# A change to a kernel

A Trainium2 kernel in raw Bass. Each change is traced through the code before it is run; then its result is given, and at the end why.

## The inputs

From the reference program:

~~~python
kernel_name = 'mk_macaron_d1_jaxref_r4_38c966'
~~~

The reference program's inputs, by name, type and shape:

~~~text
L0_attn_x: float32 [4, 512, 512]
L0_attn_w_in: float32 [2560, 512]
L0_attn_w_out: float32 [512, 512]
L0_ffn_switch_w: float32 [8, 262144]
L0_ffn_switch_b: float32 [8]
L0_ffn_w1: float32 [8, 32, 32]
L0_ffn_b1: float32 [8, 32]
L0_ffn_w2: float32 [8, 32, 32]
L0_ffn_b2: float32 [8, 32]
L0_ffn_w3: float32 [512, 512]
L0_ffn_b3: float32 [512]
~~~

## The kernel

This version passes the check below. Parts that the changes do not touch are left out, as marked.

~~~python
from contextlib import ExitStack
import concourse.bass as bass
from concourse import mybir
P = 128
ALU = mybir.AluOpType
ACT = mybir.ActivationFunctionType
AX = mybir.AxisListType
F32 = mybir.dt.float32
F32R = mybir.dt.float32r
BF16 = mybir.dt.bfloat16
B, S, D = 4, 512, 512
NT = S // P
KC = D // P
E, TOPK = 8, 2
HD = 32
HPC = P // HD
CHUNK = 64
ROLES = 5
GUARD = 1e-6
LN_EPS = 1e-5
RMS_EPS = 1.1920928955078125e-07
A_MIN, A_MAX = 0.6, 0.9995
TAKEN = -3e38
FB = HD + 1
JOB_Q, JOB_A, JOB_K, JOB_V, JOB_G = range(ROLES)
IN_JOBS = ROLES * KC
H_JOBS = TOPK * KC
class Steps:
    def __init__(self, eng, sem):
        self.eng, self.sem, self.base, self.n = eng, sem, 0, 0
    def mark(self, ins):
        self.n += 1
        ins.then_inc(self.sem, 1)
        return self.base + self.n
    def wait(self, value):
        self.eng.wait_ge(self.sem, value)
    def do(self, ins):
        self.wait(self.mark(ins))
def macaron_kernel(nc, x, w_in, w_out, switch_w, switch_b, w1, b1, w2, b2, w3, b3, out):
    x2_dram = nc.dram_tensor("x2_dram", (B, S, D), F32).ap()
    with ExitStack() as ctx:
        def sb(name, shape, dt=F32, into=ctx):
            return into.enter_context(nc.sbuf_tensor(name, shape, dt))
        def sem(name):
            return ctx.enter_context(nc.semaphore(name))
# ... lines 46 to 66 left out
        x1 = sb("x1", [P, NT, D])
# ... lines 68 to 73 left out
            xl = sb("xl", [P, KC, S], F32R, into=region)
# ... lines 75 to 107 left out
        x1p = sb("x1p", [P, NT, D])
# ... lines 109 to 119 left out
        stats = sb("stats", [P, NT, 6])
# ... lines 121 to 124 left out
        neg_half = sb("neg_half", [P, NT * HPC])
# ... lines 126 to 137 left out
        fence = sb("fence", [P, 1])
# ... lines 139 to 147 left out
        def is_late(f):
            return isinstance(f, int) and f >= B
        def ffn_set(f):
            return (late1 if f % 2 else late0) if is_late(f) else ffn0
        def xt_slot(f, c):
            return c if is_late(f) else c % 2
        def ffn_input(f):
            if isinstance(f, int) and f > B:
                return ((xa1, s_xa1, 16), (x1p, s_xa2, 16), (xa, s_xa, 16 * (B + 2)))[f - B - 1]
            return xa, s_xa, 16 * (f + 1)
        def hid_set(f, c):
            return hid1 if is_late(f) and c % 2 else hid0
        banks = [ctx.enter_context(nc.psum_tensor(f"bank{i}", [P, 512], F32)) for i in range(8)]
        in_bank = banks[0:4]
        t_bank = banks[4:6]
        o_bank = banks[6:8]
        s_small = sem("s_small")
        s_xr = [sem(f"s_xr{i}") for i in range(2)]
        SW_PARTS = [1, 1, 4, 4]
# ... lines 167 to 193 left out
        s_h = sem("s_h")
        s_gelu = sem("s_gelu")
        s_hh = sem("s_hh")
        s_hl = sem("s_hl")
        s_ob = sem("s_ob")
        s_obf = sem("s_obf")
        s_zh = sem("s_zh")
        s_zl = sem("s_zl")
# ... lines 202 to 204 left out
        s_t2 = sem("s_t2")
        s_t2a = sem("s_t2a")
        s_t2v = sem("s_t2v")
        s_in = sem("s_in")
        s_ina = sem("s_ina")
# ... lines 210 to 225 left out
        FIRST = ["O0", "O1", "O2", "O3", "W0", "W1", "W2", "W3"]
        ROW = ["A0", "A1", "O0", "O1", "O2", "A2", "O3", "W0", "W1", "W2", "W3", "A3"]
        row_base = len(FIRST)
        last_base = row_base + (B - 1) * len(ROW)
        late_base = last_base + NT
        def job_first(name):
            return FIRST.index(name)
        def job_row(b, name):
            return b * len(ROW) + (row_base + ROW.index(name))
        def job_last(name):
            return last_base + int(name[1])
        def job_late(f, name):
            n, r = int(name[1]), f - B
            if name[0] == "O":
                return late_base + (n if r == 0 else KC + 8 * (r - 1) + 2 * n + 1)
            return late_base + KC + (8 * r + 2 * n if r < B - 1 else 8 * (B - 1) + n)
        EVENTS = [(0, t, 0, B) for t in range(NT)]
        EVENTS += [(1, 0, 0, B - 1), (1, 1, 0, B - 1), (1, 0, B - 1, B), (1, 1, B - 1, B),
                   (1, 2, 0, B - 1), (1, 2, B - 1, B), (1, 3, 0, B - 1), (1, 3, B - 1, B)]
        def event(phase, t, whole):
            return 1 + max(n for n, (p, u, lo, hi) in enumerate(EVENTS) if (p, u) == (phase, t)
                           and (whole or lo == 0))
        def mm3(pe, res, a_hi, a_lo, b_hi, b_lo, start, stop):
            pe.matmul(res, a_hi, b_hi, start=start, stop=False)
            pe.matmul(res, a_hi, b_lo, start=False, stop=False)
            return pe.matmul(res, a_lo, b_hi, start=False, stop=stop)
        block = ctx.enter_context(nc.Block())
        @block.sync
        def _(sp):
            def row_of(src, f):
                return src[f].rearrange("(t p) d -> p t d", p=P)
            def chunk_load(src, t, rows):
                dst = xa if t % 2 == 0 else x1p
                sp.dma_start(dst[:, 0:rows], src[0:rows, t * P:(t + 1) * P, :].rearrange("b p d -> p b d")
                             ).then_inc(s_xr[t % 2], 16)
            def weight_load(t):
                n = E * D // SW_PARTS[t]
                src = switch_w[:, t].rearrange("p d e c -> p (d e c)")
                dst = route_w[:, t].rearrange("p d e c -> p (d e c)")
                for i in range(SW_PARTS[t]):
                    sp.dma_start(dst[:, i * n:(i + 1) * n], src[:, i * n:(i + 1) * n]).then_inc(s_sw[t][i], 16)
            def table_loads():
                for n, (w, bias) in enumerate(((w1, b1), (w2, b2))):
                    sp.dma_start(tab[n][:, 0:HD, :], w.partition_broadcast(HPC)).then_inc(s_small, 16)
                    sp.dma_start(tab[n][:, HD, :], bias.partition_broadcast(HPC)).then_inc(s_small, 16)
                sp.dma_start(b3_half[:], b3.partition_broadcast(P)).then_inc(s_small, 16)
                sp.dma_start(sw_bias[:], switch_b.partition_broadcast(P)).then_inc(s_small, 16)
# ... lines 273 to 290 left out
            def store_x2(b, t, src, job):
                sp.wait_ge(s_obf, job + 1)
                sp.dma_start(x2_dram[b, t * P:(t + 1) * P, :], src[:, t, :]).then_inc(s_x2, 16)
            with sp.Fori(0, B - 1) as b:
                sp.wait_ge(s_obf, b * len(ROW) + row_base)
                sp.dma_start(xa[:], row_of(x, b + 1)).then_inc(s_xa, 16)
                for t in range(NT):
                    store_x2(b, t, x1p, job_row(b, f"A{t}"))
            sp.wait_ge(s_x2, 16 * NT * (B - 1))
            sp.wait_ge(s_obf, last_base)
            chunk_load(x2_dram, 0, B - 1)
            chunk_load(x2_dram, 1, B - 1)
# ... lines 303 to 311 left out
            for t in range(NT):
                store_x2(B - 1, t, x1, job_last(f"A{t}"))
            sp.wait_ge(s_rn, event(1, 2, False))
            sp.dma_start(xa[:], row_of(x2_dram, 0)).then_inc(s_xa, 16)
            sp.wait_ge(s_rm, 2 * NT)
            sp.dma_start(xa1[:], row_of(x2_dram, 1)).then_inc(s_xa1, 16)
            sp.dma_start(x1p[:], row_of(x2_dram, 2)).then_inc(s_xa2, 16)
            for f in range(B, 2 * B):
                for t in range(NT):
                    sp.wait_ge(s_obf, job_late(f, f"W{t}") + 1)
                    sp.dma_start(out[f - B, t * P:(t + 1) * P, :], x1[:, t, :]).then_inc(s_out[t], 16)
                if f == B:
                    sp.wait_ge(s_x2, 16 * NT * B)
# ... lines 325 to 328 left out
        def _(pe):
            def route(phase):
                if phase == 1:
                    pe.wait_ge(s_obf, late_base - 1)
                for t in range(NT):
                    pe.wait_ge(s_rn, event(phase, t, True))
                    xn = xnw if t % 2 == 0 else xnr
                    for d in range(D // HD):
                        if d % (D // HD // SW_PARTS[t]) == 0:
                            pe.wait_ge(s_sw[t][d // (D // HD // SW_PARTS[t])], 16 * (phase + 1))
                        mm = pe.matmul(o_bank[0][:, 0:E * HD], xn[:, d * P:(d + 1) * P],
                                       route_w[:, t, d],
                                       start=(t == 0 and d == 0), stop=(t == NT - 1 and d == D // HD - 1))
                    mm.then_inc(s_rm, 1)
            def logits(phase):
                if phase == 1:
                    pe.wait_ge(s_obf, late_base)
                pe.wait_ge(s_mix, phase + 1)
                pe.matmul(o_bank[1][:, 0:B * E], ones[:], lmix[:].rearrange("p b e -> p (b e)"),
                          start=True, stop=True).then_inc(s_lg, 1)
            def t1(f, c, after_row, after_ffn):
                if c == 0:
                    pe.wait_ge(s_xn, NT * (f + 1))
                if c >= 2:
                    pe.wait_ge(s_t1e, KC * f + c - 1)
                elif after_row is not None:
                    pe.wait_ge(s_mse if c == 0 else s_qn, KC * (after_row + 1))
                elif after_ffn:
                    pe.wait_ge(s_t1e, KC * f - 1 + c)
                for t in range(NT):
                    tp = pe.transpose(t_bank[c % 2][:, t * P:(t + 1) * P],
                                      xnw[:, t * D + c * P:t * D + (c + 1) * P], ident[:])
                tp.then_inc(s_t1, 1)
            def hidden(f, c, after_row, after_ffn):
                use = ffn_set(f)
                if c == 0:
                    pe.wait_ge(s_sel[0], f + 1)
                pe.wait_ge(s_t1e, KC * f + c + 1)
                pe.wait_ge(s_xtl, KC * f + c + 1)
                for k in range(TOPK):
                    j = TOPK * c + k
                    if j >= 4:
                        pe.wait_ge(s_gelu, H_JOBS * f + j - 3)
                    elif after_row is not None:
                        pe.wait_ge(s_ina, IN_JOBS * after_row + 17 + j)
                        if j == 2:
                            pe.wait_ge(s_u, KC * (after_row + 1))
                    elif after_ffn:
                        pe.wait_ge(s_gelu, H_JOBS * f - 3 + j)
                    mm3(pe, in_bank[j % 4][:], use["w_hi"][0][:, k, :], use["w_lo"][0][:, k, :],
                        use["xt_hi"][:, xt_slot(f, c), :], use["xt_lo"][:, xt_slot(f, c), :], True, True).then_inc(s_h, 1)
            def bank_free(job, first=False):
                if not first:
                    pe.wait_ge(s_obf, job - 1)
            def experts_out(f, c, job, first=False):
                use = ffn_set(f)
                if c == 0:
                    pe.wait_ge(s_sel[1], f + 1)
                bank_free(job, first)
                _, hi, lo = hid_set(f, c)
                bank = o_bank[job_bank(job)]
                for k in range(TOPK):
                    pe.wait_ge(s_hl, H_JOBS * f + TOPK * c + k + 1)
                    mm = mm3(pe, bank[:], use["w_hi"][1][:, k, :], use["w_lo"][1][:, k, :], hi[:, k, :],
                             lo[:, k, :], k == 0, k == TOPK - 1)
                mm.then_inc(s_ob, 1)
            def project(t, job, a_hi, a_lo, w_hi, w_lo, chunks=range(KC), chunk_wait=lambda k: None):
                if chunks[0] == 0:
                    bank_free(job)
                tok = slice(t * P, (t + 1) * P)
                bank = o_bank[job_bank(job)]
                for k in chunks:
                    chunk_wait(k)
                    mm = mm3(pe, bank[:], a_hi[:, k, tok], a_lo[:, k, tok], w_hi[:, k, :], w_lo[:, k, :],
                             k == 0, k == KC - 1)
                if chunks[-1] == KC - 1:
                    mm.then_inc(s_ob, 1)
            def w3_tile(f, t, job):
                use = ffn_set(f)
                def z_ready(k):
                    if t == 0:
                        pe.wait_ge(s_zh, KC * f + k + 1)
                        pe.wait_ge(s_zl, KC * f + k + 1)
                project(t, job, use["z_hi"], use["z_lo"], w3_hi, w3_lo, chunk_wait=z_ready)
            def out_tile(b, t, job, chunks=range(KC)):
                if t == 0:
                    pe.wait_ge(s_yh, KC * b + chunks[-1] + 1)
                    pe.wait_ge(s_yl, KC * b + chunks[-1] + 1)
                project(t, job, y_hi, y_lo, wo_hi, wo_lo, chunks)
            def t2(b, t):
                pe.wait_ge(s_xn1, NT * b + t + 1)
                if t >= 2:
                    pe.wait_ge(s_t2a, NT * b + t - 1)
                    pe.wait_ge(s_t2v, NT * b + t - 1)
                for c in range(KC):
                    tp = pe.transpose(t_bank[t % 2][:, c * P:(c + 1) * P],
                                      xnw[:, t * D + c * P:t * D + (c + 1) * P], ident[:])
                tp.then_inc(s_t2, 1)
            def in_part(b, first):
                pe.wait_ge(s_t2a, NT * (b + 1))
                pe.wait_ge(s_t2v, NT * (b + 1))
                for c in range(KC):
                    if first:
                        pe.wait_ge(s_whi, 3 + c)
                        if c < 3:
                            pe.wait_ge(s_wlo, 1 + c)
                        else:
                            pe.wait_ge(s_wlp, 3)
                    for r in range(ROLES):
                        j = ROLES * c + r
                        bank = in_bank[j % 4]
                        if j < 4:
                            pe.wait_ge(s_gelu, H_JOBS * b + 5 + j)
                        else:
                            pe.wait_ge(s_ina, IN_JOBS * b + j - 3)
                            if (j - 4) % ROLES == JOB_V:
                                pe.wait_ge(s_u, KC * b + (j - 4) // ROLES + 1)
                        for k in range(KC):
                            pe.matmul(bank[:], win_hi[:, c, r, k, :], xh[:, k, :], start=(k == 0), stop=False)
                            pe.matmul(bank[:], win_hi[:, c, r, k, :], xl[:, k, :], start=False, stop=False)
                        for k in range(KC):
                            mm = pe.matmul(bank[:], win_lo[:, c, r, k, :], xbf[:, k, :], start=False,
                                           stop=(k == KC - 1))
                        mm.then_inc(s_in, 1)
                        if r == JOB_A:
                            pe.wait_ge(s_sq, KC * b + c + 1)
                            if c >= 1:
                                pe.wait_ge(s_mse, KC * b + c)
                            for t in range(NT):
                                mm = pe.matmul(t_bank[0][:, t * HPC:(t + 1) * HPC], q_sq[:, t * P:(t + 1) * P],
                                               head_of[:], start=True, stop=True)
                            mm.then_inc(s_ms, 1)
                        if r == (JOB_V if c == KC - 1 else JOB_G):
                            pe.wait_ge(s_rsw, KC * b + c + 1)
                            if c >= 1:
                                pe.wait_ge(s_qn, KC * b + c)
                            for t in range(NT):
                                mm = pe.transpose(t_bank[1][:, t * P:(t + 1) * P],
                                                  rs_wide[:, t].rearrange("p j c -> p (j c)"), ident[:])
                            mm.then_inc(s_rst, 1)
            def job_bank(job):
                return job_parity[0]
            job_parity = [0]
            def run(parity, fn, *args, **part):
                job_parity[0] = parity % 2
                fn(*args, **part)
            def row_end(b):
                f = b + 1
                def do(name, **part):
                    job, parity = job_row(b, name), row_base + ROW.index(name)
                    n = int(name[1])
                    if name[0] == "O":
                        run(parity, experts_out, f, n, job)
                    elif name[0] == "W":
                        run(parity, w3_tile, f, n, job)
                    else:
                        run(parity, out_tile, b, n, job, **part)
                for c in range(KC):
                    t1(f, c, b, False)
                    if c in (1, 2):
                        do(f"A{c - 1}", chunks=range(KC - 1))
                hidden(f, 0, b, False)
                hidden(f, 1, b, False)
                for name in ("A0", "A1"):
                    do(name, chunks=range(KC - 1, KC))
                do("O0")
                hidden(f, 2, b, False)
                do("O1")
                hidden(f, 3, b, False)
                for name in ROW[ROW.index("O2"):]:
                    if name == "W3":
                        t2(f, 0)
                    if name == "A3":
                        t2(f, 1)
                        t2(f, 2)
                    do(name)
                t2(f, 3)
            pe.wait_ge(s_pc, 1)
            route(0)
            for c in range(KC):
                t1(0, c, None, False)
            logits(0)
            hidden(0, 0, None, False)
            hidden(0, 1, None, False)
            for c in range(KC):
                run(c, experts_out, 0, c, job_first(f"O{c}"), c < 2)
                if c < 2:
                    hidden(0, c + 2, None, False)
            pe.wait_ge(s_whi, 1)
            pe.wait_ge(s_wlp, 1)
            for t in range(NT):
                if t == 3:
                    t2(0, 0)
                run(t, w3_tile, 0, t, job_first(f"W{t}"))
            for t in range(1, NT):
                t2(0, t)
            in_part(0, True)
            row_end(0)
            with pe.Fori(1, B - 1) as b:
                in_part(b, False)
                row_end(b)
            in_part(B - 1, False)
            for chunks in (range(KC - 1), range(KC - 1, KC)):
                for t in range(2):
                    run(last_base + t, out_tile, B - 1, t, job_last(f"A{t}"), chunks)
            for t in range(2, NT):
                run(last_base + t, out_tile, B - 1, t, job_last(f"A{t}"))
            route(1)
            for c in range(KC):
                t1(B, c, B - 1, False)
            logits(1)
            hidden(B, 0, B - 1, False)
            hidden(B, 1, B - 1, False)
            for f in range(B, 2 * B):
                for c in range(KC):
                    if f > B:
                        job = job_late(f - 1, f"W{c}")
                        run(job, w3_tile, f - 1, c, job)
                    run(job_late(f, f"O{c}"), experts_out, f, c, job_late(f, f"O{c}"))
                    if c < 2:
                        hidden(f, c + 2, B - 1, f > B)
                    if f + 1 < 2 * B:
                        if c in (1, 2):
                            t1(f + 1, 2 * c - 2, None, True)
                            t1(f + 1, 2 * c - 1, None, True)
                        if c == 3:
                            hidden(f + 1, 0, None, True)
                            hidden(f + 1, 1, None, True)
            for t in range(NT):
                job = job_late(2 * B - 1, f"W{t}")
                run(job, w3_tile, 2 * B - 1, t, job)
        @block.scalar
        def _(act):
            def route_exp(phase):
                act.wait_ge(s_sh, phase + 1)
                act.activation(probs[:], lg[:], ACT.Exp).then_inc(s_exp, 1)
            def t1_out(f, c):
                use = ffn_set(f)
                act.wait_ge(s_t1, KC * f + c + 1)
                if is_late(f) and f > B + 1:
                    if c == 0:
                        act.wait_ge(s_zl, KC * (f - 1))
                        act.wait_ge(s_h, H_JOBS * (f - 1))
                elif c == 0 and not (isinstance(f, int) and f in (0, B + 1)):
                    act.wait_ge(s_zl, KC * f)
                act.activation(use["xt"][:, c, :], t_bank[c % 2][:], ACT.Copy)
                act.activation(use["xt_hi"][:, xt_slot(f, c), :], t_bank[c % 2][:], ACT.Copy).then_inc(s_t1e, 1)
            def gelu(f, c):
                for k in range(TOPK):
                    act.wait_ge(s_h, H_JOBS * f + TOPK * c + k + 1)
                    if is_late(f) or not (isinstance(f, int) and f == 0 and c == 0):
                        bufs = 2 if is_late(f) else 1
                        act.wait_ge(s_hl, H_JOBS * f + TOPK * (c - bufs) + k + 1)
                    act.activation(hid_set(f, c)[0][:, k, :], in_bank[(TOPK * c + k) % 4][:], ACT.Gelu,
                                   bias=ffn_set(f)["sel"][0][:, k, HD:FB]).then_inc(s_gelu, 1)
            def hidden_hi(f, c, read_job):
                src, hi, _ = hid_set(f, c)
                if read_job is not None:
                    act.wait_ge(s_ob, read_job + 1)
                for k in range(TOPK):
                    act.wait_ge(s_gelu, H_JOBS * f + TOPK * c + k + 1)
                    act.activation(hi[:, k, :], src[:, k, :], ACT.Copy).then_inc(s_hh, 1)
            def z_out(f, c, job):
                act.wait_ge(s_obf, job + 1)
                if is_late(f) and f >= B + 2 and c == 0:
                    act.wait_ge(s_ob, job_late(f - 2, "W3") + 1)
                use = ffn_set(f)
                act.activation(use["z_hi"][:, c, :], use["xt"][:, c, :], ACT.Copy).then_inc(s_zh, 1)
            def ffn(f, job, begun=lambda: None, between=lambda: None):
                t1_out(f, 0)
                t1_out(f, 1)
                begun()
                gelu(f, 0)
                t1_out(f, 2)
                gelu(f, 1)
                t1_out(f, 3)
                between()
                gelu(f, 2)
                z_out(f, 0, job("O0"))
                gelu(f, 3)
                for c in range(1, KC):
                    z_out(f, c, job(f"O{c}"))
            def t2_out(b):
                for t in range(NT):
                    act.wait_ge(s_t2, NT * b + t + 1)
                    src = t_bank[t % 2][:].rearrange("p (c s) -> p c s", c=KC)
                    cols = slice(t * P, (t + 1) * P)
                    act.activation(xh[:, :, cols], src, ACT.Copy)
                    act.activation(xbf[:, :, cols], src, ACT.Copy).then_inc(s_t2a, 1)
            def y_out(b, c):
                act.wait_ge(s_y, KC * b + c + 1)
                act.activation(y_hi[:, c, :], yt[:], ACT.Copy).then_inc(s_yh, 1)
            def group(b, c):
                def bank(r):
                    act.wait_ge(s_in, IN_JOBS * b + ROLES * c + r + 1)
                    return in_bank[(ROLES * c + r) % 4][:]
                src = bank(JOB_Q)
                if c >= 1:
                    act.wait_ge(s_ms, KC * b + c)
                act.activation(q_sq[:], src, ACT.Square).then_inc(s_sq, 1)
                if c >= 1:
                    act.wait_ge(s_qm, KC * b + c)
                act.activation(qt[:], src, ACT.Copy).then_inc(s_ina, 1)
                src = bank(JOB_A)
                act.activation(decay[:], src, ACT.Sigmoid, bias=two[:]).then_inc(s_ina, 1)
                act.wait_ge(s_ms, KC * b + c + 1)
                if c >= 1:
                    act.wait_ge(s_rs, KC * b + c)
                act.activation(ms[:], t_bank[0][:, 0:NT * HPC], ACT.Identity, scale=1.0 / HD,
                               bias=rms_eps[:]).then_inc(s_mse, 1)
                src = bank(JOB_K)
                act.activation(kt[:], src, ACT.Tanh).then_inc(s_ina, 1)
                src = bank(JOB_V)
                if c >= 1:
                    act.wait_ge(s_y, KC * b + c)
                    y_out(b, c - 1)
                act.activation(vt[:], src, ACT.Copy).then_inc(s_ina, 1)
                src = bank(JOB_G)
                act.activation(gt[:], src, ACT.Sigmoid).then_inc(s_ina, 1)
            def attention(b):
                for c in range(KC):
                    group(b, c)
            def split_hi(i, dst, src):
                act.wait_ge(s_raw[i], 16)
                act.activation(dst, src, ACT.Copy).then_inc(s_whi, 1)
            def split_in(g):
                split_hi(2 + g, win_hi[:, g].rearrange("p r k n -> p (r k n)"), raw[:, (g + 2) % 3, :])
            def begun():
                w3_raw = raw[:, 0, 0:KC * D]
                act.wait_ge(s_raw[0], 16)
                act.activation(w3_raw, w3_raw, ACT.Copy, scale=0.5).then_inc(s_w3h, 1)
                route_exp(0)
                act.wait_ge(s_w3h, 1)
                split_hi(0, w3_hi[:].rearrange("p k n -> p (k n)"), w3_raw)
                split_hi(1, wo_hi[:].rearrange("p k n -> p (k n)"), raw[:, 1, 0:KC * D])
            act.wait_ge(s_small, 16 * 6)
            act.activation(b3_half[:], b3_half[:], ACT.Copy, scale=0.5).then_inc(s_b3, 1)
            act.wait_ge(s_pc, 1)
            ffn(0, job_first, begun, lambda: split_in(0))
            split_in(1)
            split_in(2)
            t2_out(0)
            split_in(3)
            act.wait_ge(s_wlo, 3)
            act.wait_ge(s_wlp, 3)
            with act.Fori(0, B - 1) as b:
                attention(b)
                ffn(b + 1, lambda name: job_row(b, name), lambda: y_out(b, KC - 1))
                t2_out(b + 1)
            attention(B - 1)
            y_out(B - 1, KC - 1)
            for c in range(KC):
                t1_out(B, c)
            route_exp(1)
            for c in range(2):
                gelu(B, c)
                hidden_hi(B, c, None)
            for f in range(B, 2 * B):
                for c in range(KC):
                    z_out(f, c, job_late(f, f"O{c}"))
                    if f + 1 < 2 * B:
                        if c in (1, 2):
                            t1_out(f + 1, 2 * c - 2)
                            t1_out(f + 1, 2 * c - 1)
# ... lines 693 to 700 left out
        def _(pool):
            own = Steps(pool, s_po)
            for ap, value in ((ident, 0.0), (diag, 0.0), (head_of, 1.0), (neg_half, -0.5), (two, 2.0), (ones, 1.0),
                              (rms_eps, RMS_EPS)):
                own.mark(pool.memset(ap[:], value))
            for e in range(E):
                own.mark(pool.memset(rank[:, e:e + 1], float(E - e)))
            own.wait(own.n)
            own.mark(pool.affine_select(out=ident[:], in_=ident[:], compare_op=ALU.not_equal, fill=1.0, base=0,
                                        pattern=[[-1, P]], channel_multiplier=1))
            for j in range(HPC):
# ... lines 712 to 717 left out
            def route_rstd(n):
                _, t, lo, hi = EVENTS[n]
                pool.wait_ge(s_rv, n + 1)
                pool.tensor_tensor(rstd[:, lo:hi, t], mv[:, lo:hi, t, 1], neg_half[:, 0:hi - lo],
                                   ALU.pow).then_inc(s_rp, 1)
            def xt_split(f, c):
                pool.wait_ge(s_t1e, KC * f + c + 1)
                if c >= 2 and not is_late(f):
                    pool.wait_ge(s_h, H_JOBS * f + TOPK * (c - 1))
                use, slot = ffn_set(f), xt_slot(f, c)
                pool.tensor_tensor(use["xt_lo"][:, slot, :], use["xt"][:, c, :], use["xt_hi"][:, slot, :],
                                   ALU.subtract).then_inc(s_xtl, 1)
            def z_split(f, c):
                use = ffn_set(f)
                pool.wait_ge(s_zh, KC * f + c + 1)
                pool.tensor_tensor(use["z_lo"][:, c, :], use["xt"][:, c, :], use["z_hi"][:, c, :],
                                   ALU.subtract).then_inc(s_zl, 1)
            def residual_bias(f, t):
                ap = ffn_input(f)[0][:, t, :]
                pool.wait_ge(s_xn, NT * f + t + 1)
                pool.tensor_tensor(ap, ap, b3_half[:], ALU.add).then_inc(s_xb, 1)
            def ffn(f):
                for c in range(KC):
                    xt_split(f, c)
                for c in range(KC):
                    z_split(f, c)
            def ln_rstd(b):
                for t in range(NT):
                    pool.wait_ge(s_v1, NT * b + t + 1)
                    pool.tensor_tensor(rstd1[:, t:t + 1], mv1[:, t, 1:2], neg_half[:, 0:1],
                                       ALU.pow).then_inc(s_p1, 1)
            def group(b, c):
                pool.wait_ge(s_mse, KC * b + c + 1)
                if c >= 1:
                    pool.wait_ge(s_rsw, KC * b + c)
                pool.tensor_tensor(rs[:], ms[:], neg_half[:], ALU.pow).then_inc(s_rs, 1)
                pool.wait_ge(s_rs, KC * b + c + 1)
                if c >= 1:
                    pool.wait_ge(s_rst, KC * b + c)
                pool.tensor_tensor(rs_wide[:].rearrange("p t j c -> p (t j) c"),
                                   rs[:].unsqueeze(2).to_broadcast([P, NT * HPC, HD]),
                                   ones[:, 0:1].unsqueeze(2).to_broadcast([P, NT * HPC, HD]),
                                   ALU.mult).then_inc(s_rsw, 1)
                pool.wait_ge(s_ina, IN_JOBS * b + ROLES * c + JOB_G + 1)
                pool.tensor_tensor(gv[:], gt[:], vt[:], ALU.mult).then_inc(s_gv, 1)
                pool.wait_ge(s_gv, KC * b + c + 1)
                pool.tensor_tensor(vt[:], vt[:], gv[:], ALU.subtract).then_inc(s_w, 1)
            def split_lo(i, dst, src, hi):
                pool.wait_ge(s_whi, i + 1)
                pool.tensor_tensor(dst, src, hi, ALU.subtract).then_inc(s_wlp, 1)
# ... lines 768 to 809 left out
        def _(ve):
            own = Steps(ve, s_ve)
            def route_event(n):
                phase, t, lo, hi = EVENTS[n]
                slot = xa if t % 2 == 0 else x1p
                xn = xnw if t % 2 == 0 else xnr
                if lo == 0:
                    ve.wait_ge(s_xr[t % 2], 16 * (2 * phase + t // 2 + 1))
                def src(b):
                    return x1[:, t, :] if lo > 0 else slot[:, b, :]
                for b in range(lo, hi):
                    m = own.mark(ve.bn_stats(stats[:, b, :], src(b)))
                own.wait(m)
                for b in range(lo, hi):
                    m = own.mark(ve.bn_aggr(mv[:, b, t, :], stats[:, b, :]))
                own.wait(m)
                ve.tensor_scalar(mv[:, lo:hi, t, 1], mv[:, lo:hi, t, 1], LN_EPS, None, ALU.add).then_inc(s_rv, 1)
                ve.wait_ge(s_rp, n + 1)
# ... lines 828 to 834 left out
            def choose(phase):
                def over_e(ap):
                    return ap.unsqueeze(2).to_broadcast([P, B, E])
# ... lines 838 to 848 left out
                for k, of in enumerate((lg, lg2)):
                    own.do(ve.tensor_reduce(red[:], of[:], AX.X, ALU.max))
                    ins = ve.tensor_tensor(of[:], of[:], over_e(red[:]), ALU.subtract)
                    if k == 0:
                        ins.then_inc(s_sh, 1)
                        ve.wait_ge(s_sh, phase + 1)
                    else:
                        own.do(ins)
                    own.do(ve.scalar_tensor_tensor(out=eq[:], in0=of[:], scalar=0.0, in1=rank_b,
# ... lines 858 to 863 left out
            def gate(phase):
                ve.wait_ge(s_exp, phase + 1)
                own.do(ve.tensor_reduce(red[:], probs[:], AX.X, ALU.add))
                own.do(ve.reciprocal(red[:], red[:]))
                own.do(ve.tensor_tensor(probs[:], probs[:], red[:].unsqueeze(2).to_broadcast([P, B, E]), ALU.mult))
                for k in range(TOPK):
                    m = own.mark(ve.tensor_tensor(pick_g[:, :, k, :], pick[:, :, k, :], probs[:], ALU.mult))
                own.wait(m)
            def select(row, f, n):
                use = ffn_set(f)
                prod, w_diag, choice = use["prod"], use["w_diag"], (pick, pick_g)[n]
                sel, hi, lo = use["sel"][n], use["w_hi"][n], use["w_lo"][n]
                for k in range(TOPK):
                    m = own.mark(ve.tensor_tensor(
                        prod[:, k], tab[n][:],
                        choice[:, bass.ds(row, 1), k, :].to_broadcast([P, FB, E]), ALU.mult))
                own.wait(m)
                own.do(ve.tensor_reduce(sel[:], prod[:], AX.X, ALU.add))
                for k in range(TOPK):
                    m = own.mark(ve.tensor_tensor(
                        w_diag[:, k], sel[:, k, 0:HD].unsqueeze(1).to_broadcast([P, HPC, HD]),
                        head_of[:].unsqueeze(2).to_broadcast([P, HPC, HD]), ALU.mult))
                if n == 1:
                    m = own.mark(ve.tensor_tensor(use["b2"][:], sel[:, 0, HD:FB], sel[:, 1, HD:FB], ALU.add))
                own.wait(m)
                own.do(ve.tensor_copy(hi[:].rearrange("p k (j c) -> p k j c", j=HPC), w_diag[:]))
                ve.tensor_tensor(lo[:].rearrange("p k (j c) -> p k j c", j=HPC), w_diag[:],
# ... lines 891 to 893 left out
            def normalise(f, row):
                src, *loaded = ffn_input(f)
                ve.wait_ge(*loaded)
                for t in range(NT):
                    ve.tensor_scalar(xnw[:, t * D:(t + 1) * D], src[:, t, :], mv[:, bass.ds(row, 1), t, 0],
                                     rstd[:, bass.ds(row, 1), t], ALU.subtract, ALU.mult).then_inc(s_xn, 1)
            def split_hidden(f, c, read_job):
                src, hi, lo = hid_set(f, c)
                for k in range(TOPK):
                    ve.wait_ge(s_gelu, H_JOBS * f + TOPK * c + k + 1)
                    if k == 0 and read_job is not None:
                        ve.wait_ge(s_ob, read_job + 1)
                    own.do(ve.tensor_copy(hi[:, k, :], src[:, k, :]))
                    ve.tensor_tensor(lo[:, k, :], src[:, k, :], hi[:, k, :], ALU.subtract).then_inc(s_hl, 1)
            def hidden_lo(f, c):
                src, hi, lo = hid_set(f, c)
                for k in range(TOPK):
                    ve.wait_ge(s_hh, H_JOBS * (f - B) + TOPK * c + k + 1)
                    ve.tensor_tensor(lo[:, k, :], src[:, k, :], hi[:, k, :], ALU.subtract).then_inc(s_hl, 1)
            def add_experts(f, c, job, parity):
                ve.wait_ge(s_ob, job + 1)
                use = ffn_set(f)
                ve.scalar_tensor_tensor(out=use["xt"][:, c, :], in0=o_bank[parity % 2][:], scalar=use["b2"][:],
                                        in1=use["xt"][:, c, :], op0=ALU.add, op1=ALU.add).then_inc(s_obf, 1)
            def w3_add(f, t, job, parity):
                ve.wait_ge(s_xb, NT * f + t + 1)
                ve.wait_ge(s_ob, job + 1)
                ve.tensor_tensor(x1[:, t, :], o_bank[parity % 2][:], ffn_input(f)[0][:, t, :],
                                 ALU.add).then_inc(s_obf, 1)
            def norm1(f, t):
                ve.wait_ge(s_p1, NT * f + t + 1)
                ve.tensor_scalar(xnw[:, t * D:(t + 1) * D], x1[:, t, :], mv1[:, t, 0:1], rstd1[:, t:t + 1],
                                 ALU.subtract, ALU.mult).then_inc(s_xn1, 1)
            def w3_norm(f, t, job, parity):
                if t >= 1:
                    norm1(f, t - 1)
                w3_add(f, t, job, parity)
                ve.wait_ge(s_obf, job + 1)
                own.do(ve.bn_stats(stats[:, t, :], x1[:, t, :]))
                ve.tensor_copy(fence[:], neg_half[:, 0:1])
                own.do(ve.bn_aggr(mv1[:, t, :], stats[:, t, :]))
                ve.tensor_scalar(mv1[:, t, 1:2], mv1[:, t, 1:2], LN_EPS, None, ALU.add).then_inc(s_v1, 1)
                if t == NT - 1:
                    norm1(f, t)
            def out_add(t, job, parity, src, dst):
                ve.wait_ge(s_ob, job + 1)
                ve.tensor_tensor(dst[:, t, :], src[:, t, :], o_bank[parity % 2][:], ALU.add).then_inc(s_obf, 1)
            def t2_lo(b, t):
                ve.wait_ge(s_t2a, NT * b + t + 1)
                cols = slice(t * P, (t + 1) * P)
                ve.tensor_tensor(xl[:, :, cols], t_bank[t % 2][:].rearrange("p (c s) -> p c s", c=KC),
                                 xh[:, :, cols], ALU.subtract).then_inc(s_t2v, 1)
            def group(b, c):
                job = IN_JOBS * b + ROLES * c
                ve.wait_ge(s_ina, job + JOB_A + 1)
                own.do(ve.tensor_scalar(decay[:], decay[:], A_MIN, A_MAX, ALU.max, ALU.min))
                first = decay[:].rearrange("p (n s) -> p n s", s=CHUNK)[:, :, 0:1]
                own.do(ve.tensor_scalar(starts[:].rearrange("p (n s) -> p n s", s=CHUNK)[:, :, 0:1], first,
                                        1.0 / GUARD, None, ALU.mult))
                pref_done = own.mark(ve.tensor_tensor_scan(pref[:], decay[:], starts[:], 0.0, ALU.mult, ALU.max))
                ve.wait_ge(s_ina, job + JOB_V + 1)
                ve.tensor_tensor(kt[:], kt[:], in_bank[(ROLES * c + JOB_V) % 4][:], ALU.mult).then_inc(s_u, 1)
                ve.wait_ge(s_u, KC * b + c + 1)
                own.wait(pref_done)
                in_done = own.mark(ve.scalar_tensor_tensor(out=pref[:], in0=pref[:], scalar=1.0, in1=kt[:],
                                                           op0=ALU.min, op1=ALU.mult))
                ve.wait_ge(s_rst, KC * b + c + 1)
                ve.tensor_tensor(qt[:], qt[:], t_bank[1][:], ALU.mult).then_inc(s_qn, 1)
                own.wait(in_done)
                own.do(ve.tensor_tensor_scan(kt[:], decay[:], pref[:], 0.0, ALU.mult, ALU.add))
                ve.wait_ge(s_qn, KC * b + c + 1)
                ve.tensor_tensor(yt[:], qt[:], kt[:], ALU.mult).then_inc(s_qm, 1)
                ve.wait_ge(s_qm, KC * b + c + 1)
                ve.wait_ge(s_ina, job + JOB_G + 1)
                own.do(ve.tensor_tensor(yt[:], yt[:], gt[:], ALU.mult))
                ve.wait_ge(s_w, KC * b + c + 1)
                ve.tensor_tensor(yt[:], yt[:], vt[:], ALU.add).then_inc(s_y, 1)
            def y_low(b, c):
                ve.wait_ge(s_yh, KC * b + c + 1)
                ve.tensor_tensor(y_lo[:, c, :], yt[:], y_hi[:, c, :], ALU.subtract).then_inc(s_yl, 1)
            def split_in(g):
                ve.wait_ge(s_whi, 3 + g)
                ve.tensor_tensor(win_lo[:, g].rearrange("p r k n -> p (r k n)"), raw[:, (g + 2) % 3, :],
                                 win_hi[:, g].rearrange("p r k n -> p (r k n)"), ALU.subtract).then_inc(s_wlo, 1)
            def attention(b, before):
                for c in range(KC):
                    group(b, c)
                    before(c)
                    y_low(b, c)
            ve.wait_ge(s_pc, 1)
            for n in range(NT):
                route_event(n)
            ve.wait_ge(s_rm, NT - 1)
            normalise(0, 0)
            ve.wait_ge(s_small, 16 * 6)
            choose(0)
            select(0, 0, 0)
            gate(0)
            select(0, 0, 1)
            split_hidden(0, 0, None)
            for c in range(KC):
                if c < KC - 1:
                    split_hidden(0, c + 1, job_first(f"O{c}"))
                add_experts(0, c, job_first(f"O{c}"), c)
                if c == 1:
                    split_in(0)
            split_in(1)
            for t in range(NT):
                if t == 2:
                    own.do(ve.memset(starts[:], 0.0))
                w3_norm(0, t, job_first(f"W{t}"), t)
                if t >= 2:
                    t2_lo(0, t - 2)
            t2_lo(0, 2)
            t2_lo(0, 3)
            split_in(2)
            base = own.base + own.n
            with ve.Fori(0, B - 1) as b:
                own.base, own.n = base + b * VE_ROW_STEPS, 0
                def before(c):
                    if c == 0:
                        select(b + 1, b + 1, 0)
                        select(b + 1, b + 1, 1)
                    if c == 1:
                        normalise(b + 1, b + 1)
                attention(b, before)
                split_hidden(b + 1, 0, None)
                for name in ROW:
                    job, parity, n = job_row(b, name), row_base + ROW.index(name), int(name[1])
                    if name[0] == "O":
                        if n < KC - 1:
                            split_hidden(b + 1, n + 1, job)
                        add_experts(b + 1, n, job, parity)
                    elif name[0] == "W":
                        if n == NT - 1:
                            t2_lo(b + 1, 0)
                            own.do(ve.tensor_copy(x1p[:, n, :], x1[:, n, :]))
                        w3_norm(b + 1, n, job, parity)
                    elif n < NT - 1:
                        out_add(n, job, parity, x1, x1p)
                    else:
                        for t in range(1, NT):
                            t2_lo(b + 1, t)
                        out_add(n, job, parity, x1p, x1p)
                assert own.n == VE_ROW_STEPS, own.n
            own.base, own.n = base + (B - 1) * VE_ROW_STEPS, 0
            def early(c):
                if c in (1, 2):
                    route_event(NT + c - 1)
            attention(B - 1, early)
            for t in range(NT):
                out_add(t, job_last(f"A{t}"), last_base + t, x1, x1)
                if t < 2:
                    ve.wait_ge(s_obf, job_last(f"A{t}") + 1)
                    route_event(NT + 2 + t)
            ve.wait_ge(s_obf, late_base)
            for n in range(NT + 4, len(EVENTS)):
                route_event(n)
            ve.wait_ge(s_rm, 2 * NT - 1)
            normalise(B, 0)
            choose(1)
            select(0, B, 0)
            gate(1)
            select(0, B, 1)
# ... lines 1058 to 1060 left out
            for f in range(B, 2 * B):
                for c in range(KC):
                    if f > B:
# ... lines 1064 to 1066 left out
                        elif c == 0:
                            ve.wait_ge(s_x2, 16 * NT * B)
                        w3_add(f - 1, c, job, job)
                    add_experts(f, c, job_late(f, f"O{c}"), job_late(f, f"O{c}"))
                    if f + 1 < 2 * B:
# ... lines 1072 to 1081 left out
            for t in range(NT):
                job = job_late(2 * B - 1, f"W{t}")
                ve.wait_ge(s_out[t], 16 * (B - 1))
                w3_add(2 * B - 1, t, job, job)
VE_ROW_STEPS = 54
def kernel(**inputs):
# ... lines 1088 to 1107 left out
    for name, arr in arrays.items():
        arr = np.ascontiguousarray(arr)
        feed[f"in_{name}"] = arr
        args.append(nc.dram_tensor(f"in_{name}", arr.shape, mybir.dt.from_np(arr.dtype), kind="ExternalInput").ap())
    args.append(nc.dram_tensor("out_0", (B, S, D), F32, kind="ExternalOutput").ap())
# ... lines 1113 to 1116 left out
~~~

## The check

Each version is built for the chip and then run in the instruction-level simulator with its race detector on. The run must end, and the outputs must be finite and agree with the reference within bounds. A version can fail by a data race, a semaphore race, a deadlock, NaN or inf, wrong values, a read of memory that it has not written, or a refusal by the build. The simulator fills memory that was never written with NaN and refuses most reads of bytes that still belong to an earlier tile.

## Change 1, to the kernel above

~~~diff
--- before.py
+++ after.py
@@ -416,12 +416,11 @@
                     pe.wait_ge(s_yl, KC * b + chunks[-1] + 1)
                 project(t, job, y_hi, y_lo, wo_hi, wo_lo, chunks)
             def t2(b, t):
+                if t == 0:
+                    pe.wait_ge(s_gelu, H_JOBS * (b + 1))
                 pe.wait_ge(s_xn1, NT * b + t + 1)
-                if t >= 2:
-                    pe.wait_ge(s_t2a, NT * b + t - 1)
-                    pe.wait_ge(s_t2v, NT * b + t - 1)
                 for c in range(KC):
-                    tp = pe.transpose(t_bank[t % 2][:, c * P:(c + 1) * P],
+                    tp = pe.transpose(in_bank[t][:, c * P:(c + 1) * P],
                                       xnw[:, t * D + c * P:t * D + (c + 1) * P], ident[:])
                 tp.then_inc(s_t2, 1)
             def in_part(b, first):
@@ -437,9 +436,7 @@
                     for r in range(ROLES):
                         j = ROLES * c + r
                         bank = in_bank[j % 4]
-                        if j < 4:
-                            pe.wait_ge(s_gelu, H_JOBS * b + 5 + j)
-                        else:
+                        if j >= 4:
                             pe.wait_ge(s_ina, IN_JOBS * b + j - 3)
                             if (j - 4) % ROLES == JOB_V:
                                 pe.wait_ge(s_u, KC * b + (j - 4) // ROLES + 1)
@@ -507,7 +504,8 @@
             route(0)
             for c in range(KC):
                 t1(0, c, None, False)
-            logits(0)
+                if c == 1:
+                    logits(0)
             hidden(0, 0, None, False)
             hidden(0, 1, None, False)
             for c in range(KC):
@@ -536,7 +534,8 @@
             route(1)
             for c in range(KC):
                 t1(B, c, B - 1, False)
-            logits(1)
+                if c == 1:
+                    logits(1)
             hidden(B, 0, B - 1, False)
             hidden(B, 1, B - 1, False)
             for f in range(B, 2 * B):
@@ -611,7 +610,7 @@
             def t2_out(b):
                 for t in range(NT):
                     act.wait_ge(s_t2, NT * b + t + 1)
-                    src = t_bank[t % 2][:].rearrange("p (c s) -> p c s", c=KC)
+                    src = in_bank[t][:].rearrange("p (c s) -> p c s", c=KC)
                     cols = slice(t * P, (t + 1) * P)
                     act.activation(xh[:, :, cols], src, ACT.Copy)
                     act.activation(xbf[:, :, cols], src, ACT.Copy).then_inc(s_t2a, 1)
@@ -665,10 +664,9 @@
             act.activation(b3_half[:], b3_half[:], ACT.Copy, scale=0.5).then_inc(s_b3, 1)
             act.wait_ge(s_pc, 1)
             ffn(0, job_first, begun, lambda: split_in(0))
-            split_in(1)
-            split_in(2)
+            for g in range(1, KC):
+                split_in(g)
             t2_out(0)
-            split_in(3)
             act.wait_ge(s_wlo, 3)
             act.wait_ge(s_wlp, 3)
             with act.Fori(0, B - 1) as b:
@@ -925,23 +923,28 @@
                 ve.tensor_scalar(xnw[:, t * D:(t + 1) * D], x1[:, t, :], mv1[:, t, 0:1], rstd1[:, t:t + 1],
                                  ALU.subtract, ALU.mult).then_inc(s_xn1, 1)
             def w3_norm(f, t, job, parity):
+                w3_add(f, t, job, parity)
+                ve.wait_ge(s_obf, job + 1)
+                m = own.mark(ve.bn_stats(stats[:, t, :], x1[:, t, :]))
+                own.wait(m)
                 if t >= 1:
                     norm1(f, t - 1)
-                w3_add(f, t, job, parity)
-                ve.wait_ge(s_obf, job + 1)
-                own.do(ve.bn_stats(stats[:, t, :], x1[:, t, :]))
-                ve.tensor_copy(fence[:], neg_half[:, 0:1])
+                else:
+                    ve.tensor_copy(fence[:], neg_half[:, 0:1])
                 own.do(ve.bn_aggr(mv1[:, t, :], stats[:, t, :]))
                 ve.tensor_scalar(mv1[:, t, 1:2], mv1[:, t, 1:2], LN_EPS, None, ALU.add).then_inc(s_v1, 1)
                 if t == NT - 1:
+                    t2_lo(f, 0)
                     norm1(f, t)
+                    for u in range(1, NT):
+                        t2_lo(f, u)
             def out_add(t, job, parity, src, dst):
                 ve.wait_ge(s_ob, job + 1)
                 ve.tensor_tensor(dst[:, t, :], src[:, t, :], o_bank[parity % 2][:], ALU.add).then_inc(s_obf, 1)
             def t2_lo(b, t):
                 ve.wait_ge(s_t2a, NT * b + t + 1)
                 cols = slice(t * P, (t + 1) * P)
-                ve.tensor_tensor(xl[:, :, cols], t_bank[t % 2][:].rearrange("p (c s) -> p c s", c=KC),
+                ve.tensor_tensor(xl[:, :, cols], in_bank[t][:].rearrange("p (c s) -> p c s", c=KC),
                                  xh[:, :, cols], ALU.subtract).then_inc(s_t2v, 1)
             def group(b, c):
                 job = IN_JOBS * b + ROLES * c
@@ -995,17 +998,11 @@
                 if c < KC - 1:
                     split_hidden(0, c + 1, job_first(f"O{c}"))
                 add_experts(0, c, job_first(f"O{c}"), c)
-                if c == 1:
-                    split_in(0)
+            split_in(0)
+            for t in range(NT):
+                w3_norm(0, t, job_first(f"W{t}"), t)
+            own.do(ve.memset(starts[:], 0.0))
             split_in(1)
-            for t in range(NT):
-                if t == 2:
-                    own.do(ve.memset(starts[:], 0.0))
-                w3_norm(0, t, job_first(f"W{t}"), t)
-                if t >= 2:
-                    t2_lo(0, t - 2)
-            t2_lo(0, 2)
-            t2_lo(0, 3)
             split_in(2)
             base = own.base + own.n
             with ve.Fori(0, B - 1) as b:
@@ -1024,16 +1021,13 @@
                         if n < KC - 1:
                             split_hidden(b + 1, n + 1, job)
                         add_experts(b + 1, n, job, parity)
+                        if n == 1:
+                            own.do(ve.tensor_copy(x1p[:, NT - 1, :], x1[:, NT - 1, :]))
                     elif name[0] == "W":
-                        if n == NT - 1:
-                            t2_lo(b + 1, 0)
-                            own.do(ve.tensor_copy(x1p[:, n, :], x1[:, n, :]))
                         w3_norm(b + 1, n, job, parity)
                     elif n < NT - 1:
                         out_add(n, job, parity, x1, x1p)
                     else:
-                        for t in range(1, NT):
-                            t2_lo(b + 1, t)
                         out_add(n, job, parity, x1p, x1p)
                 assert own.n == VE_ROW_STEPS, own.n
             own.base, own.n = base + (B - 1) * VE_ROW_STEPS, 0
~~~

### Trace

1. Hunks in order.
- `t2`: adds `pe.wait_ge(s_gelu, H_JOBS * (b + 1))` at `t == 0`, drops the `s_t2a`/`s_t2v` waits, writes `in_bank[t]`.
- `in_part`: drops the `s_gelu` wait for `j < 4`.
- PE: `logits(0)` and `logits(1)` move to just after `t1(.., 1)`.
- `t2_out` reads `in_bank[t]`.
- ACT prologue: `split_in(3)` moves before `t2_out(0)`.
- `w3_norm`: `norm1(f, t - 1)` moves after `bn_stats`; all `t2_lo` calls move into `t == NT - 1`.
- `t2_lo` reads `in_bank[t]`.
- DVE prologue: `split_in(0)` after the experts; `starts` memset and `split_in(1)` after the W tiles.
- DVE row loop: the `x1p[:, 3]` copy moves to job O1.

2. Are the `in_bank` banks free when `t2` writes? Their earlier readers are the 8 `gelu` of ffn f; `s_gelu >= 8(f+1)` is 8, 16, 32 for f = 0, 1, 3, which covers all. Attention readers of row f-1 were waited for by `hidden` (`s_ina`, `s_u`). In `in_part`, `s_t2a` and `s_t2v >= NT * (b + 1)` cover the t2 readers, and the `s_gelu` wait of `t2(b, 0)` precedes on PE, so the dropped wait is implied. Shapes [P, 512] are unchanged. ACT reads the bank before `s_t2a`, DVE after it.

3. Do the dropped waits free anything else? `t_bank` is no longer used by `t2`; `t1` keeps its `s_mse`/`s_qn`/`s_t1e` waits. `t_bank[0]` in `in_part` follows `t1_out` through `s_t1e`, which PE waited on in `hidden`. `xh`, `xl`, `xbf` are rewritten after `s_t2`, which follows the previous `in_part` matmuls on PE. Closed by those waits.

4. Row loop, deadlock? For b = 0: `row_base` = 8, W0..W3 are jobs 15..18, A3 is 19. PE: W0, W1, W2, `t2(1,0)`, W3, `t2(1,1)`, `t2(1,2)`, A3, `t2(1,3)`. DVE: W0, W1 (`norm1(1,0)`, `s_xn1` = 5), W2 (6), W3 (`w3_add`, 7, `t2_lo(1,0)`, 8, `t2_lo(1,1..3)`), `out_add`. `t2(1,0)` needs 5, from DVE W1, which needs PE W1. PE W3 needs `s_obf >= 17`, from DVE W1. `t2(1,2)` needs 7, from DVE W3. A3 needs `s_obf >= 18`, from DVE W2. `t2(1,3)` needs 8, behind `t2_lo(1,0)`, which needs ACT `t2_out`, free after `ffn`. `t2_lo(1,3)` needs `t2(1,3)`, which PE reaches without DVE's `out_add`. No cycle; later trips shift the counts by 12 and 4.

5. Prologue splits, deadlock? ACT order: `s_whi` 1, 2, 3 in `ffn`, then `split_in(1..3)` waiting on `s_raw[3..5]`, then `t2_out(0)`. Slots `raw[:, (g + 2) % 3]` are 2, 0, 1, 2 for g = 0..3. Slot 2 is reloaded for g = 3 and is read first by DVE `split_in(0)` (`s_wlo` = 1), which now runs after `add_experts(0, 3)` and before any `w3_norm`. It needs only `s_whi >= 3`, given before `gelu(0, 2)`. Slots 0 and 1 are read first by the w3 and wo low splits on Pool. DVE `split_in(1)` now sits behind `t2_out(0)`, hence behind ACT `split_in(3)`; by the slot indices, the g = 3 load has no reason to need it. The SP raw loads and Pool's main sequence are left out; the printed lines show no cycle.

6. Moved `logits`. PE: `t1(0,0)`, `t1(0,1)`, `logits(0)` (waits `s_mix`), `t1(0,2)`. DVE runs `normalise(0, 0)` then `choose(0)`; ACT runs `t1_out` 0 and 1, then `route_exp(0)`. None of these needs `t1(0,2)` in the printed lines. Phase 1: ACT `t1_out(B, 2)` waits for `t1(B,2)`, behind `logits(1)`, which needs `s_obf >= late_base` and `s_mix >= 2` from `choose(1)`; the `Exp` is needed only by `gate`. The `s_mix` increment in `choose` is left out. `o_bank[1]` keeps its waits.

7. Is the moved `x1p[:, 3]` copy ordered? It reads `x1[:, 3]`, written by the previous W3 `w3_add` and waited by `s_obf >= job + 1`; it is overwritten at this row's W3, later, after `own.do`. It writes `x1p[:, 3]`, which `store_x2(b-1, 3, x1p, A3)` reads by DMA. For b = 1 that store is issued after `s_obf >= 20`. SP then issues the `xa` load of trip b = 1, and DVE `normalise(2, 2)` waits `s_xa >= 48` before the ROW loop. The Trainium skill, "DMA: Bandwidth & Descriptors", states that a semaphore increment lands after every earlier write of that SDMA engine; both transfers span 128 partitions and so all 16 engines. That same `s_xa` wait is the only printed DVE link to the stores, and it already stands ahead of A0 and A1, which rewrite `x1p[:, 0]` and `x1p[:, 1]` earlier than O1. The new place is behind it as well. For b = 0, `x1p` readers in `route_event` finished on DVE long before.

8. `starts` and `xl`. The memset formerly ran before every `t2_lo(0, *)`; it now runs after them. If `starts` shared bytes with `xl`, `xh` or `xbf`, this would matter; allocations are mostly left out. `starts` is read in `group` while `xl` is live for later `c`, so those cannot share. The memset may share with the region of ffn 0 or `raw`: it now runs later than before relative to W2 and W3, and `split_in(1)`, `split_in(2)` follow it. Previously `split_in(2)` followed it too, and ACT's raw reads ran around it, so `raw` is likely not touched, though `split_in(1)` read its slot before the old memset. First read is `group(0, 0)`, after `own.do`.

9. `w3_norm` ordering. `bn_stats` waits `s_obf`; `own.wait(m)` precedes `bn_aggr`. `norm1(f, t-1)` waits `s_p1`, from Pool `ln_rstd`, from `s_v1` of tile t-1, already given. `norm1` writes `xnw[:, (t-1)*D:]`, read by `t1(f, *)`, complete since W jobs follow on PE. It reads `mv1[:, t-1]`, disjoint from `mv1[:, t]`. `bn_aggr` of the next row rewrites `mv1` after many waits. `stats[:, t]` is per tile.

10. Step counts. Row loop marks: `w3_norm` has 2 as before, the copy 1; `VE_ROW_STEPS` = 54 holds. The prologue count is unchanged. `s_obf` increments keep ROW order; `s_t2v` counts 4 per row in order, `s_xn1` likewise. `t2_lo(f, 0)` reads `xh[:, :, 0:128]` while ACT writes other columns; banks differ per t.

11. `act.wait_ge(s_wlo, 3)` is met after DVE `split_in(2)`, needing `s_whi >= 5`, given. `in_part(0, True)` waits `s_wlo >= 1 + c` unchanged. The DVE order t2_lo, memset, `split_in(1)`, `split_in(2)` needs nothing from `in_part`.

12. No certain fault appears. The riskiest new access is the PE transpose into `in_bank[t]`, closed by `pe.wait_ge(s_gelu, H_JOBS * (b + 1))`. Residual risks: the earlier `x1p[:, 3]` write against the previous row's store, resting on the `s_xa` wait, and ACT `split_in(3)` before `t2_out(0)`, resting on left-out SP and Pool order, where a deadlock could hide. The forecast is a pass.

Verdict before the run: it passes the check (chance of passing: 66 in 100).

### Result

The version passed the check.

## Why change 1 passed

A near version read memory that it had not written, or went out of bounds:

~~~text
RuntimeError: Attempt to read data for sbuf tensor starts (id: 19) accessed memory that's potentially conflicting with
  - route_w (line 43, 
~~~

From that version to this one:

~~~diff
--- before.py
+++ after.py
@@ -1002,4 +1002,5 @@
             for t in range(NT):
                 w3_norm(0, t, job_first(f"W{t}"), t)
+            own.do(ve.memset(starts[:], 0.0))
             split_in(1)
             split_in(2)
~~~

The easiest place to break was the zeroing of `starts`, which the change moves out of the W loop. In `group`, `tensor_scalar` writes only `[:, :, 0:1]` of each `CHUNK`: 8 of 512 columns, taking the width from `decay` (the allocation is left out). Then `ve.tensor_tensor_scan(pref[:], decay[:], starts[:], ...)` reads all of them. In the printed code the other 504 columns get their zeros only from `own.do(ve.memset(starts[:], 0.0))`.

The near version lacks that line. Its message names `starts` and lists `route_w` as conflicting, so the two share SBUF bytes; the list is cut off, and the reading instruction, not named, is likely the scan in `group(0, 0)`. The deciding rule comes from the check and the message: bytes must be written under the name `starts` before being read under it.

Here the memset follows DVE's `s_ob` waits, and those jobs follow `route(0)`'s matmuls on PE; the Trainium skill, "PSUM — Partial Sum Buffer", states that matmuls complete in program order. So phase 0's reads of `route_w` are finished. `own.do` waits for the memset before the first scan. On a chip, stale bytes would likely enter the scan's `ALU.max` (not run).

The trace in hindsight. Step 8 closed the place the near version broke: "First read is `group(0, 0)`, after `own.do`". It never noted that only 8 of 512 columns are otherwise written, and it offered only ffn 0's region or `raw` as further sharers, holding `raw` unlikely; the message names `route_w`. Step 12 ranked the `in_bank[t]` transpose riskier.

Step 7 is false in "the only printed DVE link to the stores": `ve.wait_ge(s_x2, 16 * NT * B)` is printed too, though it comes after the row loop. The counts in steps 2, 4, 5, 7, 10 and 11 recount correctly.

Steps 5, 6 and 8 rested on left-out lines. The run settles the `split_in(3)` deadlock doubt and, for the simulator only, the `x1p[:, 3]` doubt.

To carry over. When a change reshuffles a prologue loop that contained a one-time memset, find the buffer's first whole read and check which columns anything else writes under that name. Confirm the memset survives, precedes that read, and follows the last reader of the tensor that held those bytes.
